# A change to a kernel

A Trainium2 kernel in raw Bass. Each change is traced through the code before it is run; then its result is given, and at the end why.

## The kernel

This version passes the check below. Parts that the changes do not touch are left out, as marked.

~~~python
from contextlib import ExitStack
import concourse.bass as bass
from concourse import mybir
F32 = mybir.dt.float32
BF16 = mybir.dt.bfloat16
I32 = mybir.dt.int32
ALU = mybir.AluOpType
ACT = mybir.ActivationFunctionType
AX = mybir.AxisListType
P = 128
D = 128
W = D + 1
EPS = 1e-5
BATCH = 7
SKIP = 1 << 17
DIGIT = 256
QUAD = 4
RING = 4
def graph_kernel(nc, x, src, dst, edge_weight, W_enc, b_enc, Wm1, bm1, Wm2, bm2, Wu, bu, gamma, beta,
                 W_out, b_out, W0, b0, W1, b1, fc0, bf0, fc1, bf1, out):
    N = x.shape[0]
    E = src.shape[0]
    T = -(-E // (P * 2 * BATCH)) * 2 * BATCH
    IT = T // (2 * BATCH)
    FULL = E // T
# ... lines 26 to 32 stand in the diff
    UNITS = -(-N // ROWS)
    LAST = N - ROWS
    assert T < DIGIT and N < DIGIT * DIGIT
    with ExitStack() as ctx:
        def sb(name, shape, dt=F32):
            return ctx.enter_context(nc.sbuf_tensor(name, shape, dt))
        def sem(name):
            return ctx.enter_context(nc.semaphore(name))
        def dram(name, shape):
            return nc.dram_tensor(name, shape, F32, kind="Internal").ap()
        msg_sum = dram("msg_sum", [TR, W])
        hop1 = dram("hop1", [TR, W])
        hop2 = dram("hop2", [TR, W])
# ... lines 46 to 51 left out
        before = sb("before", [P, P])
# ... lines 53 to 62 left out
        eps = sb("eps", [P, 1])
        zeros = sb("zeros", [P, ZROWS * W])
        nat = sb("nat", [P, 12, D])
        wT = sb("wT", [P, 9, D])
        gates = sb("gates", [P, 2, 64])
        cols = sb("cols", [P, 7])
        rows = sb("rows", [P, 7, D])
        bfs = sb("bfs", [P, 2])
# ... lines 71 to 75 left out
        raw = sb("raw", [P, 2, T], I32)
        raw_w = sb("raw_w", [P, T])
        edges = sb("edges", [P, T, 4])
# ... lines 79 to 83 left out
        class EdgeSet:
            def __init__(self, name):
                self.same = sb(f"{name}_same", [P, T])
                self.gat = sb(f"{name}_gat", [P, 2, T], I32)
                self.sca = sb(f"{name}_sca", [P, T], I32)
                self.hk = sb(f"{name}_hk", [P, 2])
                self.eq = sb(f"{name}_eq", [P, 4, P])
                self.widx = sb(f"{name}_widx", [P, 2], I32)
        by_dst_set = EdgeSet("dst")
        by_src_set = EdgeSet("src")
# ... lines 94 to 105 left out
        junk = sb("junk", [P, DIGIT])
# ... lines 107 to 111 left out
        st_gat = sb("st_gat", [P, 2, 2, BATCH], I32)
# ... lines 113 to 120 left out
        xin = sb("xin", [P, RING, QUAD, D])
        hin = sb("hin", [P, RING, QUAD, W])
        rin = sb("rin", [P, RING, QUAD, W])
# ... lines 124 to 139 stand in the diff
        s_load = sem("s_load")
        s_edge = sem("s_edge")
        s_fill = sem("s_fill")
        s_zero = sem("s_zero")
# ... lines 144 to 150 stand in the diff
        s_wm = sem("s_wm")
        s_wme = sem("s_wme")
# ... lines 153 to 155 left out
        def link(dve, ins):
            linked[0] += 1
            ins.then_inc(s_dve, 1)
            dve.wait_ge(s_dve, linked[0])
        s_waited = sem("s_waited")
        def own_wait(eng):
            eng.sem_inc(s_waited, 1)
# ... lines 163 to 165 left out
        class SortPass:
            def __init__(self, name):
                self.hot1 = sem(f"{name}_hot1")
                self.used1 = sem(f"{name}_used1")
                self.total = sem(f"{name}_total")
                self.based = sem(f"{name}_based")
                self.hot2 = sem(f"{name}_hot2")
                self.prefix = sem(f"{name}_prefix")
                self.ranked = sem(f"{name}_ranked")
                self.used2 = sem(f"{name}_used2")
                self.placed = sem(f"{name}_placed")
                self.staged = sem(f"{name}_staged")
                self.sent = [sem(f"{name}_sent{h}") for h in range(2)]
                self.loaded = sem(f"{name}_loaded")
                self.chain = sem(f"{name}_chain")
# ... lines 181 to 191 left out
        def make_hot(dve, target, digit, t):
            for j in range(BATCH):
                ins = dve.tensor_scalar(target[:, j, :], digits_b[:, :], digit[:, bass.ds(t + j, 1)], None,
# ... lines 195 to 235 left out
        def ranks_vector(dve, ph, i, h, first, low):
# ... lines 237 to 249 left out
            if low:
                done = i * 8 + h * 4
# ... lines 252 to 279 left out
        def sort_pool(pool, ph, target):
            pool.wait_ge(ph.placed, 2 * IT)
            def batch(i, h, first):
                t = i * (2 * BATCH) + h * BATCH
                if not first:
                    pool.wait_ge(ph.sent[h], i * (16 * BATCH))
                    own_wait(pool)
                pool.tensor_copy(pos[:, h, :], positions[:, bass.ds(t, BATCH)]).then_inc(ph.staged, 1)
                pool.tensor_copy(load4[:, h, :, :], edges[:, bass.ds(t, BATCH), :]).then_inc(ph.staged, 1)
                pool.wait_ge(ph.staged, i * 4 + 2 * h + 2)
                own_wait(pool)
                for j in range(BATCH):
                    pool.indirect_dma_start(
                        target, bass.IndirectOffsetOnAxis(ap=pos[:, h, j:j + 1], axis=0), load4[:, h, j, :],
                        None, bounds_check=P * T - 1, oob_is_err=False).then_inc(ph.sent[h], 16)
# ... lines 295 to 298 left out
                batch(i, 1, False)
        def sort_load(sp, ph, target):
# ... lines 301 to 314 stand in the diff
            link(dve, dve.tensor_scalar(tmp2[:, :], keyf[:, :], -1.0, head_row[:, 0:1], ALU.mult, ALU.add))
            link(dve, dve.tensor_tensor(tmp1[:, :], tmp1[:, :], tmp2[:, :], ALU.mult))
            link(dve, dve.tensor_tensor(tmp2[:, :], keyf[:, :], tmp1[:, :], ALU.add))
            link(dve, dve.scalar_tensor_tensor(out=tmp2[:, 0:T - 1], in0=es.same[:, 1:T], scalar=float(SKIP),
                                               in1=tmp2[:, 0:T - 1], op0=ALU.mult, op1=ALU.add))
            link(dve, dve.tensor_copy(tmp2[:, T - 1:T], tail_row[:, :]))
            link(dve, dve.tensor_copy(es.sca[:, :], tmp2[:, :]))
            link(dve, dve.tensor_copy(es.hk[:, 0:1], keyf[:, 0:1]))
# ... lines 323 to 351 stand in the diff
                self.sorting = sorting
                name = f"e{turn}"
                self.turn, self.es, self.table, self.gathers, self.layer = turn, es, table, gathers, layer
                self.n = BATCH * len(gathers)
                self.staged = sem(f"{name}_staged")
                self.gat = [sem(f"{name}_gat{h}") for h in range(2)]
                self.used = sem(f"{name}_used")
                if layer is not None:
                    self.turned = sem(f"{name}_turned")
                    self.copied = sem(f"{name}_copied")
                    self.mixed = sem(f"{name}_mixed")
                    self.added = sem(f"{name}_added")
                self.messages = sem(f"{name}_messages")
                self.chain = sem(f"{name}_chain")
                self.summed = sem(f"{name}_summed")
                self.sent = [sem(f"{name}_sent{h}") for h in range(2)]
                self.parts, self.joined, self.joinedc, self.stored = s_parts, s_joined, s_joinedc, s_stored
        def edge_pool(pool, ph):
            es = ph.es
            def gather(i, h, first):
                pool.wait_ge(ph.staged, i * 2 + h + 1)
                if not first:
                    pool.wait_ge(ph.used, i * 2 + h - 1)
                own_wait(pool)
                for g, (tab, row, c) in enumerate(ph.gathers):
                    for j in range(BATCH):
                        pool.indirect_dma_start(
                            got[:, h, g, j, 0:c], None, tab,
                            bass.IndirectOffsetOnAxis(ap=st_gat[:, h, g, j:j + 1], axis=0),
                            bounds_check=N - 1, oob_is_err=False).then_inc(ph.gat[h], 16)
# ... lines 382 to 404 left out
        def edge_tensor(pe, ph):
            es = ph.es
# ... lines 407 to 436 left out
            last.then_inc(ph.joined, 1)
# ... lines 438 to 440 left out
        def edge_scalar(act, ph):
            def batch(i, h, first):
                if ph.layer is not None:
                    for g in range(2):
# ... lines 445 to 447 left out
                        ins = act.activation(gT[:, g, :, :], turned[g], ACT.Copy).then_inc(ph.copied, 1)
                    act.wait_ge(ph.added, i * 2 + h + 1)
                    if not first:
                        act.wait_ge(ph.summed, i * 2 + h)
                    act.activation(msg[:, :, 0:D], pre[:, :, :], ACT.Relu).then_inc(ph.messages, 1)
                else:
                    act.wait_ge(ph.gat[h], i * (16 * ph.n) + 16 * ph.n)
                    if not first:
                        act.wait_ge(ph.summed, i * 2 + h)
                    for j in range(BATCH):
                        last = act.activation(msg[:, j, :], got[:, h, 0, j, :], ACT.Copy,
                                              scale=wcol[:, bass.ds(i * (2 * BATCH) + h * BATCH + j, 1)])
                    last.then_inc(ph.messages, 1)
            batch(0, 0, True)
            batch(0, 1, False)
# ... lines 463 to 474 stand in the diff
                    dve.wait_ge(ph.mixed, i * 2 + h + 1)
                    if not first:
                        dve.wait_ge(ph.messages, i * 2 + h)
                    dve.tensor_tensor(pre[:, :, :], mixed, ww[:, 7 * ph.layer + 2, :].unsqueeze(1)
                                      .to_broadcast([P, BATCH, D]), ALU.add).then_inc(ph.added, 1)
                dve.wait_ge(ph.messages, i * 2 + h + 1)
                dve.wait_ge(ph.gat[h], i * (16 * ph.n) + 16 * ph.n)
# ... lines 482 to 487 left out
                for j in range(BATCH):
                    last = run[:, 1 - h, BATCH - 1, :] if j == 0 else run[:, h, j - 1, :]
                    ins = dve.scalar_tensor_tensor(out=run[:, h, j, :], in0=last,
                                                   scalar=es.same[:, bass.ds(t + j, 1)], in1=msg[:, j, :],
                                                   op0=ALU.mult, op1=ALU.add)
                    ins.then_inc(ph.chain, 1)
                    dve.wait_ge(ph.chain, i * (2 * BATCH) + h * BATCH + j + 1)
                dve.sem_inc(ph.summed, 1)
                if ph.sorting is not None:
                    ranks_vector(dve, ph.sorting, i, h, i is 0, ph.layer == 0)
            link(dve, dve.memset(run[:, 1, BATCH - 1, :], 0.0))
            if ph.layer is not None:
# ... lines 500 to 507 stand in the diff
                batch(i, 0, False, True)
                batch(i, 1, False, True)
            batch(IT - 1, 0, False, False)
            batch(IT - 1, 1, False, False)
            dve.wait_ge(ph.joined, ph.turn + 1)
            dve.tensor_copy(merged[:, :, :], ps[:, 6, :].rearrange("p (b n) -> p b n", b=2)[:, :, 0:W])\
               .then_inc(ph.joinedc, 1)
        def edge_sync(sp, ph):
# ... lines 516 to 519 left out
            sp.wait_ge(ph.stored, 32 * (ph.turn + 1))
        class Unit:
            def __init__(self, i, c):
                self.round = i + c // RING
                self.slot = c % RING
                self.par = c % 2
                self.u = self.round * RING + self.slot
                self.looped = not isinstance(i, int)
                self.base = LAST if not self.looped and self.u == UNITS - 1 else self.u * ROWS
            def after(self, n):
                return self.looped or self.u >= n
        def in_step(eng, stages):
            depth = max(offset for offset, _ in stages)
            first = -(-depth // RING) + 1
            rounds = UNITS // RING
            def straight(steps):
                for s in steps:
                    for offset, stage in stages:
                        if 0 <= s - offset < UNITS:
                            stage(Unit(0, s - offset))
            straight(range(first * RING))
            with eng.Fori(first, rounds) as i:
                for k in range(RING):
                    for offset, stage in stages:
                        stage(Unit(i, k - offset))
            straight(range(rounds * RING, UNITS + depth))
        s_ab = [sem(f"s_ab{r}") for r in range(RING)]
        s_x = [sem(f"s_x{r}") for r in range(RING)]
        s_res = [sem(f"s_res{r}") for r in range(RING)]
        USES = [len(range(r, UNITS, RING)) for r in range(RING)]
        class DensePhase:
            def __init__(self, turn, a, b, target, layer, late_x, gated):
                name = f"d{turn}"
                self.a, self.b, self.target, self.layer, self.late_x = a, b, target, layer, late_x
                self.gated = gated
                self.turn = turn
                self.ab_before = 32 * (turn - 1)
                self.x_before = 16 * max(0, turn - 2)
                self.turned = sem(f"{name}_turned")
                self.copied = sem(f"{name}_copied")
                self.mixed = sem(f"{name}_mixed")
                if not gated:
                    self.stats = sem(f"{name}_stats")
# ... lines 563 to 569 stand in the diff
                    self.std2 = sem(f"{name}_std2")
                    self.recip2 = sem(f"{name}_recip2")
                    self.added = sem(f"{name}_added")
                if turn == 2:
                    self.turned2 = sem(f"{name}_turned2")
                    self.copied2 = sem(f"{name}_copied2")
# ... lines 576 to 588 stand in the diff
            def x_ready(self, t):
                return (t.round + 1) * 16 + self.x_before * USES[t.slot]
            def res_stored(self, t):
                return t.round * 16 + 16 * (self.turn - 1) * USES[t.slot]
        d1 = DensePhase(1, (x, xin, D), (msg_sum, rin, W), n1_table, 0, False, False)
        d2 = DensePhase(2, (n1_table, hin, D), (msg_sum, rin, W), x1_table, 1, (x, xin), False)
        d3 = DensePhase(3, (hop1, hin, W), (hop2, rin, W), out, None, (x1_table, xin), True)
        def node_rows(tab, base, c):
            return tab[bass.ds(base, ROWS), 0:c].rearrange("(p j) c -> p j c", j=QUAD)
        def dense_sync(sp, ph):
            def load(t):
                if t.after(RING):
                    sp.wait_ge(ph.turned, t.u * 2 - (RING - 1) * 2)
                    if ph.gated:
                        own_wait(sp)
                        sp.wait_ge(ph.degrees, t.u - (RING - 1))
                own_wait(sp)
                for tab, tile, c in (ph.a, ph.b):
                    sp.dma_start(tile[:, t.slot, :, 0:c], node_rows(tab, t.base, c)).then_inc(s_ab[t.slot], 16)
            def load_x(t):
                if t.after(RING):
                    sp.wait_ge(ph.added, t.u - (RING - 1))
                own_wait(sp)
                tab, tile = ph.late_x
                sp.dma_start(tile[:, t.slot, :, :], node_rows(tab, t.base, D)).then_inc(s_x[t.slot], 16)
            def store(t):
                sp.wait_ge(ph.done, t.u + 1)
                if not t.looped and t.u == UNITS - 1:
                    r = (UNITS - 2) % RING
                    sp.wait_ge(s_res[r], 16 * ph.turn * USES[r])
                own_wait(sp)
                sp.dma_start(node_rows(ph.target, t.base, D), res[:, t.slot, :, :]).then_inc(s_res[t.slot], 16)
            if ph.turn == 1:
                in_step(sp, [(0, load), (7, store)])
# ... lines 623 to 629 stand in the diff
            return ps[:, bank, :].rearrange("p (j e) -> p j e", j=QUAD)
        def turn_quad(pe, bank, tile):
# ... lines 632 to 637 stand in the diff
                if t.after(1):
                    pe.wait_ge(ph.copied, t.u * (2 if ph.gated else 3))
                turn_quad(pe, 0, ph.a[1][:, t.slot]).then_inc(ph.turned, 1)
                last = turn_quad(pe, 1, ph.b[1][:, t.slot])
                if not ph.gated:
                    last = pe.transpose(ps[0:QUAD, 2, 0:P], rin[:, t.slot, :, D], ident[:, :])
# ... lines 644 to 652 stand in the diff
                    pe.matmul(acc[:, j * P:(j + 1) * P], aT[:, t.par, 1, j, :], ww[:, 7 * ph.layer + 5, :],
                              start=False, stop=False, skip_group_check=True)
                pe.matmul(acc, cntT[0:5, t.par, :], bias5[:, ph.layer, :, :], start=False, stop=True,
# ... lines 656 to 667 stand in the diff
                if t.after(1):
                    pe.wait_ge(ph.copied2, t.u)
                turn_quad(pe, 5, n2[:, t.par]).then_inc(ph.turned2, 1)
            def products2(t):
                pe.wait_ge(ph.copied2, t.u + 1)
                if t.after(2):
                    pe.wait_ge(ph.added, t.u - 1)
                acc = ps[:, 6 + t.par, :]
# ... lines 676 to 688 left out
        def dense_scalar(act, ph):
            def copies(t):
                for g in range(2):
# ... lines 692 to 694 left out
                    act.activation(aT[:, t.par, g, :, :], quad(g), ACT.Copy).then_inc(ph.copied, 1)
                if not ph.gated:
# ... lines 697 to 829 stand in the diff
        e2 = EdgePhase(2, by_src_set, hop1, [(x1_table, 1, D)], None, None)
        e3 = EdgePhase(3, by_src_set, hop2, [(hop1, 1, W)], None, None)
# ... lines 832 to 837 stand in the diff
                         (nat[:, 1:5, :].rearrange("p (l a) k -> p l (a k)", l=2), Wm1.rearrange("l o k -> o l k")),
                         (nat[:, 5:9, :].rearrange("p (l a) k -> p l (a k)", l=2), Wu.rearrange("l o k -> o l k")),
# ... lines 840 to 852 left out
                         (rows[:, 6, 64:D], flat(fc1.rearrange("a b -> (a b)"), 64)),
                         (bfs[:, 0:1], flat(bf0, 1)), (bfs[:, 1:2], flat(bf1, 1))):
# ... lines 855 to 869 stand in the diff
            sort_load(sp, low_pass, by_low)
# ... lines 871 to 879 left out
        def _(pool):
# ... lines 881 to 897 left out
            pool.wait_ge(s_zero2, 16 * 2 * ZDMAS)
# ... lines 899 to 904 stand in the diff
            act.activation(wT[:, :, :], ps[:, 0:3, :].rearrange("p b n -> p (b n)")[:, 0:9 * D]
# ... lines 906 to 917 left out
        def _(pe):
# ... lines 919 to 930 left out
            for l in range(2):
                front = nat[:, 0, :] if l == 0 else scaleL[:, 0, :]
                shift = colsB[:, l, :]
# ... lines 934 to 940 left out
                product(7 * l + 6, [(colsB[:, 3 + l, :], ua)])
# ... lines 942 to 948 stand in the diff
            pe.wait_ge(high_pass.used1, 2 * IT)
            pe.sem_inc(high_pass.total, 1)
            dense_tensor(pe, d1)
# ... lines 952 to 967 stand in the diff
            dve.wait_ge(s_const, 5)
# ... lines 969 to 981 left out
            for l in range(2):
                last = dve.tensor_tensor(resid[:, l, :], ident[:, :], wT[:, 4 + 2 * l, :], ALU.add)
# ... lines 984 to 987 left out
            for l in range(2):
                link(dve, dve.tensor_tensor(bias5[:, l, :, :], ident[0:5, 0:QUAD].unsqueeze(2)
                                            .to_broadcast([5, QUAD, D]),
                                            ww[0:5, 7 * l + 6, :].unsqueeze(1).to_broadcast([5, QUAD, D]), ALU.mult))
# ... lines 992 to 1012 stand in the diff
            bases_vector(dve, low_pass, counts)
# ... lines 1014 to 1020 left out
            dve.wait_ge(high_pass.loaded, 16)
# ... lines 1022 to 1028 stand in the diff
_INS = ["x", "src", "dst", "edge_weight", "L0_gnn_W_enc", "L0_gnn_b_enc", "L0_gnn_Wm1", "L0_gnn_bm1",
        "L0_gnn_Wm2", "L0_gnn_bm2", "L0_gnn_Wu", "L0_gnn_bu", "L0_gnn_gamma", "L0_gnn_beta", "L0_gnn_W_out",
# ... lines 1031 to 1051 left out
~~~

## The check

Each version is built for the chip and then run in the instruction-level simulator with its race detector on. The run must end, and the outputs must be finite and agree with the reference within bounds. A version can fail by a data race, a semaphore race, a deadlock, NaN or inf, wrong values, a read of memory that it has not written, or a refusal by the build. The simulator fills memory that was never written with NaN and refuses most reads of bytes that still belong to an earlier tile.

## Change 1, to the kernel above

~~~diff
--- before.py
+++ after.py
@@ -26,7 +26,7 @@
     REST = E - FULL * T
     HEAD = N + 1
     TAIL = HEAD + P
-    ZROWS = 33
+    ZROWS = 16
     TR = -(-(TAIL + P) // (P * ZROWS)) * P * ZROWS
     ZDMAS = TR // (P * ZROWS)
     ROWS = QUAD * P
@@ -124,16 +124,19 @@
         res = sb("res", [P, RING, QUAD, D])
         aT = sb("aT", [P, 2, 2, QUAD, P])
         cntT = sb("cntT", [5, 2, P])
-        stats = sb("stats", [P, 2, 2, QUAD, 6])
-        mv = sb("mv", [P, 2, 2, QUAD, 2])
-        sd = sb("sd", [P, 2, 2, QUAD])
-        rstd = sb("rstd", [P, 2, 2, QUAD])
+        stats = sb("stats", [P, 2, RING, QUAD, 6])
+        mv = sb("mv", [P, 2, RING, QUAD, 2])
+        sd = sb("sd", [P, 2, RING, QUAD])
+        rstd = sb("rstd", [P, 2, RING, QUAD])
+        shift = sb("shift", [P, RING, QUAD])
         n2 = sb("n2", [P, 2, QUAD, D])
         n2T = sb("n2T", [P, 2, QUAD, P])
-        vout = sb("vout", [P, 2, QUAD, D])
+        vout = sb("vout", [P, RING, QUAD, D])
         dg = sb("dg", [P, RING, 4, QUAD, 2])
-        yy = sb("yy", [P, 2, 3, QUAD, D])
-        tt = sb("tt", [P, 2, 3, QUAD, 2])
+        yy = sb("yy", [P, RING, 2, QUAD, D])
+        tt = sb("tt", [P, RING, 3, QUAD, 2])
+        wfc = sb("wfc", [P, 2])
+        cfc = sb("cfc", [P, 2])
         b3f = sb("b3f", [1, 3, D])
         b3b = sb("b3b", [1, 3, QUAD, D], BF16)
         ps = ctx.enter_context(nc.psum_tensor("ps", [P, 8, 512], F32))
@@ -144,7 +147,6 @@
         s_zero2 = sem("s_zero2")
         s_c0 = sem("s_c0")
         s_const = sem("s_const")
-        s_constd = sem("s_constd")
         s_wt = sem("s_wt")
         s_wte = sem("s_wte")
         s_wd = sem("s_wd")
@@ -301,14 +303,9 @@
             for h in range(2):
                 sp.wait_ge(ph.sent[h], 16 * BATCH * IT)
             sp.dma_start(edges[:, :, :], target.rearrange("(p t) c -> p t c", t=T)).then_inc(ph.loaded, 16)
-        class SetPrep:
-            def __init__(self, name):
-                self.diag = sem(f"{name}_diag")
-                self.keys = sem(f"{name}_keys")
-                self.masked = sem(f"{name}_masked")
-                self.count = sem(f"{name}_count")
-        dst_prep, src_prep = SetPrep("dprep"), SetPrep("sprep")
-        def prep_vector(dve, es, ph):
+        prep_diag, prep_keys, prep_masked, prep_count = (sem("prep_diag"), sem("prep_keys"), sem("prep_masked"),
+                                                         sem("prep_count"))
+        def prep_vector(dve, es, turn):
             link(dve, dve.memset(es.same[:, 0:1], 0.0))
             link(dve, dve.tensor_tensor(es.same[:, 1:T], keyf[:, 0:T - 1], keyf[:, 1:T], ALU.is_equal))
             link(dve, dve.tensor_scalar(tmp1[:, :], keyf[:, :], keyf[:, 0:1], None, ALU.is_equal))
@@ -323,29 +320,29 @@
             link(dve, dve.tensor_copy(es.hk[:, 1:2], keyf[:, T - 1:T]))
             for b in range(2):
                 dve.tensor_scalar(merge_d[:, b, :], ident[:, :], es.hk[:, b:b + 1], None,
-                                  ALU.mult).then_inc(ph.diag, 1)
-            dve.wait_ge(ph.keys, 1)
+                                  ALU.mult).then_inc(prep_diag, 1)
+            dve.wait_ge(prep_keys, turn + 1)
             for a in range(2):
                 for b in range(2):
                     link(dve, dve.tensor_scalar(es.eq[:, 2 * a + b, :], ps[:, 6, b * P:(b + 1) * P],
                                                 es.hk[:, a:a + 1], None, ALU.is_equal))
                     earlier = upto if (a, b) == (0, 1) else before
                     dve.tensor_tensor(merge_f[:, 2 * a + b, :], es.eq[:, 2 * a + b, :], earlier[:, :],
-                                      ALU.mult).then_inc(ph.masked, 1)
-            dve.wait_ge(ph.count, 1)
+                                      ALU.mult).then_inc(prep_masked, 1)
+            dve.wait_ge(prep_count, turn + 1)
             link(dve, dve.tensor_scalar(merge_w[:, :], ps[:, 6, 2 * P:2 * P + 2], 0.0, float(SKIP), ALU.is_gt, ALU.mult))
             link(dve, dve.tensor_tensor(es.widx[:, :], merge_w[:, :], es.hk[:, :], ALU.add))
-        def prep_tensor(pe, es, ph):
-            pe.wait_ge(ph.diag, 2)
+        def prep_tensor(pe, es, turn):
+            pe.wait_ge(prep_diag, turn * 2 + 2)
             for b in range(2):
                 last = pe.matmul(ps[:, 6, b * P:(b + 1) * P], ones[:, :], merge_d[:, b, :], start=True, stop=True)
-            last.then_inc(ph.keys, 1)
-            pe.wait_ge(ph.masked, 4)
+            last.then_inc(prep_keys, 1)
+            pe.wait_ge(prep_masked, turn * 4 + 4)
             for b in range(2):
                 for a in range(2):
                     last = pe.matmul(ps[:, 6, 2 * P + b:2 * P + b + 1], merge_f[:, 2 * a + b, :], ones[:, 0:1],
                                      start=(a == 0), stop=(a == 1))
-            last.then_inc(ph.count, 1)
+            last.then_inc(prep_count, 1)
         s_parts, s_joined, s_joinedc, s_stored = sem("parts"), sem("joined"), sem("joinedc"), sem("stored")
         class EdgePhase:
             def __init__(self, turn, es, table, gathers, layer, sorting):
@@ -463,12 +460,14 @@
             with act.Fori(1, IT) as i:
                 batch(i, 0, False)
                 batch(i, 1, False)
+        def stage_gather(dve, ph, i, h):
+            t = i * (2 * BATCH) + h * BATCH
+            dve.tensor_copy(st_gat[:, h, 0:len(ph.gathers), :],
+                            ph.es.gat[:, 2 - len(ph.gathers):2, bass.ds(t, BATCH)]).then_inc(ph.staged, 1)
         def edge_vector(dve, ph):
             es = ph.es
             def stage(i, h):
-                t = i * (2 * BATCH) + h * BATCH
-                dve.tensor_copy(st_gat[:, h, 0:len(ph.gathers), :],
-                                es.gat[:, 2 - len(ph.gathers):2, bass.ds(t, BATCH)]).then_inc(ph.staged, 1)
+                stage_gather(dve, ph, i, h)
             def batch(i, h, first, ahead):
                 t = i * (2 * BATCH) + h * BATCH
                 if ph.layer is not None:
@@ -500,8 +499,9 @@
                 link(dve, dve.memset(msg[:, :, D:W], 1.0))
             elif ph.gathers[0][2] == D:
                 link(dve, dve.memset(got[:, :, 0, :, D:W], 1.0))
-            stage(0, 0)
-            stage(0, 1)
+            if ph.turn:
+                stage(0, 0)
+                stage(0, 1)
             batch(0, 0, True, True)
             batch(0, 1, False, True)
             with dve.Fori(1, IT - 1) as i:
@@ -563,7 +563,7 @@
                     self.var = sem(f"{name}_var")
                     self.std = sem(f"{name}_std")
                     self.recip = sem(f"{name}_recip")
-                    self.norm = sem(f"{name}_norm")
+                    self.shifted = sem(f"{name}_shifted")
                 if turn > 1:
                     self.stats2 = sem(f"{name}_stats2")
                     self.var2 = sem(f"{name}_var2")
@@ -576,13 +576,17 @@
                     self.mixed2 = sem(f"{name}_mixed2")
                 if gated:
                     self.degrees = sem(f"{name}_degrees")
+                    self.deg_chain = sem(f"{name}_deg_chain")
                     self.scaled = sem(f"{name}_scaled")
+                    self.gate_chain = sem(f"{name}_gate_chain")
                     self.gate = sem(f"{name}_gate")
                     self.gate_open = sem(f"{name}_gate_open")
-                    self.deg_chain = sem(f"{name}_deg_chain")
+                    self.biased = sem(f"{name}_biased")
+                    self.clipped = sem(f"{name}_clipped")
                     self.joined = sem(f"{name}_joined")
                     self.summed = sem(f"{name}_summed")
-                    self.ca = sem(f"{name}_ca")
+                else:
+                    self.norm = sem(f"{name}_norm")
                 self.done = self.norm if turn == 1 else sem(f"{name}_done")
             def ab_ready(self, t):
                 return (t.round + 1) * 32 + self.ab_before * USES[t.slot]
@@ -623,7 +627,7 @@
             elif ph.turn == 2:
                 in_step(sp, [(0, load), (5, load_x), (11, store)])
             else:
-                in_step(sp, [(0, load), (2, load_x), (8, store)])
+                in_step(sp, [(0, load), (4, load_x), (12, store)])
             for r in range(RING):
                 sp.wait_ge(s_res[r], 16 * ph.turn * USES[r])
         def quad(bank):
@@ -632,6 +636,8 @@
             for j in range(QUAD):
                 last = pe.transpose(quad(bank)[:, j, :], tile[:, j, 0:D], ident[:, :])
             return last
+        def product_bank(ph, t):
+            return 3 + (t.par if ph.turn == 2 else t.slot)
         def dense_tensor(pe, ph):
             def transposes(t):
                 pe.wait_ge(s_ab[t.slot], ph.ab_ready(t))
@@ -644,9 +650,10 @@
                 last.then_inc(ph.turned, 1)
             def products(t):
                 pe.wait_ge(ph.copied, t.u * 3 + 3)
-                if t.after(2):
-                    pe.wait_ge(ph.norm, t.u - 1)
-                acc = ps[:, 3 + t.par, :]
+                keep = 2 if ph.turn == 2 else RING
+                if t.after(keep):
+                    pe.wait_ge(ph.norm, t.u - keep + 1)
+                acc = ps[:, product_bank(ph, t), :]
                 for j in range(QUAD):
                     pe.matmul(acc[:, j * P:(j + 1) * P], aT[:, t.par, 0, j, :], ww[:, 7 * ph.layer + 3, :],
                               start=(j == 0), stop=False, skip_group_check=True)
@@ -656,12 +663,15 @@
                           skip_group_check=True).then_inc(ph.mixed, 1)
             def gated_products(t):
                 pe.wait_ge(ph.copied, t.u * 2 + 2)
-                if t.after(2):
-                    pe.wait_ge(ph.scaled, t.u - 1)
+                if t.after(RING):
+                    pe.wait_ge(ph.gate, t.u - RING + 1)
                 for j in range(QUAD):
                     for g in range(2):
-                        last = pe.matmul(ps[:, 3 + t.par, j * P + 64 * g:j * P + 64 * (g + 1)],
-                                         aT[:, t.par, g, j, :], gates[:, g, :], start=True, stop=True)
+                        pe.matmul(ps[:, product_bank(ph, t), j * P + 64 * g:j * P + 64 * (g + 1)],
+                                  aT[:, t.par, g, j, :], gates[:, g, :], start=True, stop=True)
+                        col = t.slot * 2 * QUAD + 2 * j + g
+                        last = pe.matmul(ps[:, 7, col:col + 1], aT[:, t.par, g, j, :], wfc[:, g:g + 1],
+                                         start=True, stop=True)
                 last.then_inc(ph.mixed, 1)
             def transposes2(t):
                 pe.wait_ge(ph.norm, t.u + 1)
@@ -697,133 +707,159 @@
                     act.activation(cntT[0:QUAD, t.par, :], ps[0:QUAD, 2, 0:P], ACT.Copy).then_inc(ph.copied, 1)
             def deviation(t):
                 act.wait_ge(ph.var, t.u + 1)
-                act.activation(sd[:, 0, t.par, :], mv[:, 0, t.par, :, 1], ACT.Sqrt,
+                act.activation(sd[:, 0, t.slot, :], mv[:, 0, t.slot, :, 1], ACT.Sqrt,
                                bias=eps[:, 0:1]).then_inc(ph.std, 1)
             def copies2(t):
                 act.wait_ge(ph.turned2, t.u + 1)
                 if t.after(2):
                     act.wait_ge(ph.mixed2, t.u - 1)
                 act.activation(n2T[:, t.par, :, :], quad(5), ACT.Copy).then_inc(ph.copied2, 1)
-            def gates_(t):
+            def first_norm(t):
+                if ph.turn == 1:
+                    if t.after(RING):
+                        act.wait_ge(s_res[t.slot], ph.res_stored(t))
+                    target = res[:, t.slot]
+                else:
+                    if t.after(2):
+                        act.wait_ge(ph.turned2, t.u - 1)
+                    target = n2[:, t.par]
+                act.wait_ge(ph.shifted, t.u + 1)
+                for j in range(QUAD):
+                    last = act.activation(target[:, j, :], quad(product_bank(ph, t))[:, j, :], ACT.Identity,
+                                          bias=shift[:, t.slot, j:j + 1], scale=rstd[:, 0, t.slot, j:j + 1])
+                last.then_inc(ph.norm, 1)
+            def open_gates(t):
+                if t.par == 0:
+                    return
                 act.wait_ge(ph.gate, t.u + 1)
-                act.activation(tt[:, t.par, 1, :, :], tt[:, t.par, 0, :, :], ACT.Sigmoid).then_inc(ph.gate_open, 1)
+                for slot in (t.slot - 1, t.slot):
+                    act.activation(tt[:, slot, 1, :, :], tt[:, slot, 0, :, :], ACT.Sigmoid).then_inc(ph.gate_open, 1)
+            def clip(t):
+                act.wait_ge(ph.biased, t.u + 1)
+                act.activation(yy[:, t.slot, 0], yy[:, t.slot, 1], ACT.Relu).then_inc(ph.clipped, 1)
             def deviation2(t):
                 act.wait_ge(ph.var2, t.u + 1)
-                act.activation(sd[:, 1, t.par, :], mv[:, 1, t.par, :, 1], ACT.Sqrt,
+                act.activation(sd[:, 1, t.slot, :], mv[:, 1, t.slot, :, 1], ACT.Sqrt,
                                bias=eps[:, 0:1]).then_inc(ph.std2, 1)
+            def deviations2(t):
+                if t.par == 0:
+                    return
+                act.wait_ge(ph.var2, t.u + 1)
+                for slot in (t.slot - 1, t.slot):
+                    act.activation(sd[:, 1, slot, :], mv[:, 1, slot, :, 1], ACT.Sqrt,
+                                   bias=eps[:, 0:1]).then_inc(ph.std2, 1)
             if ph.turn == 1:
-                in_step(act, [(0, copies), (2, deviation)])
+                in_step(act, [(0, copies), (2, deviation), (3, first_norm)])
             elif ph.turn == 2:
-                in_step(act, [(0, copies), (2, deviation), (4, copies2), (6, deviation2)])
+                in_step(act, [(0, copies), (3, first_norm), (2, deviation), (4, copies2), (6, deviation2)])
             else:
-                in_step(act, [(0, copies), (2, gates_), (3, deviation2)])
+                in_step(act, [(0, copies), (3, open_gates), (4, clip), (7, deviations2)])
         def dense_vector(dve, ph):
             def moments(k, t, value, s_stats, s_var):
                 for j in range(QUAD):
-                    last = dve.bn_stats(stats[:, k, t.par, j, :], value[:, j, :])
+                    last = dve.bn_stats(stats[:, k, t.slot, j, :], value[:, j, :])
                 last.then_inc(s_stats, 1)
                 dve.wait_ge(s_stats, t.u + 1)
                 own_wait(dve)
                 for j in range(QUAD):
-                    last = dve.bn_aggr(mv[:, k, t.par, j, :], stats[:, k, t.par, j, :])
+                    last = dve.bn_aggr(mv[:, k, t.slot, j, :], stats[:, k, t.slot, j, :])
                 last.then_inc(s_var, 1)
-            def normalise(k, t, value, target, s_recip):
-                dve.reciprocal(rstd[:, k, t.par, :], sd[:, k, t.par, :]).then_inc(s_recip, 1)
-                dve.wait_ge(s_recip, t.u + 1)
-                for j in range(QUAD):
-                    last = dve.tensor_scalar(target[:, j, :], value[:, j, :], mv[:, k, t.par, j, 0:1],
-                                             rstd[:, k, t.par, j:j + 1], ALU.subtract, ALU.mult)
-                return last
             def first_moments(t):
                 dve.wait_ge(ph.mixed, t.u + 1)
-                moments(0, t, quad(3 + t.par), ph.stats, ph.var)
-            def first_norm(t):
-                if ph.turn == 1:
-                    if t.after(RING):
-                        dve.wait_ge(s_res[t.slot], ph.res_stored(t))
-                    target = res[:, t.slot]
-                else:
-                    if t.after(2):
-                        dve.wait_ge(ph.turned2, t.u - 1)
-                    target = n2[:, t.par]
+                moments(0, t, quad(product_bank(ph, t)), ph.stats, ph.var)
+            def first_scales(t):
                 dve.wait_ge(ph.std, t.u + 1)
-                normalise(0, t, quad(3 + t.par), target, ph.recip).then_inc(ph.norm, 1)
+                dve.reciprocal(rstd[:, 0, t.slot, :], sd[:, 0, t.slot, :]).then_inc(ph.recip, 1)
+                dve.wait_ge(ph.recip, t.u + 1)
+                dve.scalar_tensor_tensor(out=shift[:, t.slot, :], in0=mv[:, 0, t.slot, :, 0], scalar=-1.0,
+                                         in1=rstd[:, 0, t.slot, :], op0=ALU.mult, op1=ALU.mult)\
+                   .then_inc(ph.shifted, 1)
             def residual(t):
                 dve.wait_ge(s_x[t.slot], ph.x_ready(t))
                 dve.wait_ge(ph.mixed2, t.u + 1)
-                if t.after(2):
-                    dve.wait_ge(ph.done, t.u - 1)
-                dve.tensor_tensor(vout[:, t.par, :, :], quad(6 + t.par), xin[:, t.slot, :, :],
+                if t.after(RING):
+                    dve.wait_ge(ph.done, t.u - RING + 1)
+                dve.tensor_tensor(vout[:, t.slot, :, :], quad(6 + t.par), xin[:, t.slot, :, :],
                                   ALU.add).then_inc(ph.added, 1)
                 dve.wait_ge(ph.added, t.u + 1)
-                moments(1, t, vout[:, t.par], ph.stats2, ph.var2)
+                moments(1, t, vout[:, t.slot], ph.stats2, ph.var2)
             def last_norm(t):
                 if t.after(RING):
                     dve.wait_ge(s_res[t.slot], ph.res_stored(t))
                 dve.wait_ge(ph.std2, t.u + 1)
-                normalise(1, t, vout[:, t.par], res[:, t.slot], ph.recip2).then_inc(ph.done, 1)
-            DEGREE_STEPS, GATE_STEPS = 5, 3
-            def step(t, steps, signal, n, ins):
-                ins.then_inc(signal, 1)
-                dve.wait_ge(signal, t.u * steps + n)
+                dve.reciprocal(rstd[:, 1, t.slot, :], sd[:, 1, t.slot, :]).then_inc(ph.recip2, 1)
+                dve.wait_ge(ph.recip2, t.u + 1)
+                for j in range(QUAD):
+                    last = dve.tensor_scalar(res[:, t.slot, j, :], vout[:, t.slot, j, :], mv[:, 1, t.slot, j, 0:1],
+                                             rstd[:, 1, t.slot, j:j + 1], ALU.subtract, ALU.mult)
+                last.then_inc(ph.done, 1)
+            TINY = 1.1754944e-38
             def degrees(t):
                 dve.wait_ge(s_ab[t.slot], ph.ab_ready(t))
                 deg = dg[:, t.slot]
-                dve.tensor_copy(deg[:, 0, :, 0], hin[:, t.slot, :, D])
-                step(t, DEGREE_STEPS, ph.deg_chain, 1, dve.tensor_copy(deg[:, 0, :, 1], rin[:, t.slot, :, D]))
-                step(t, DEGREE_STEPS, ph.deg_chain, 2,
-                     dve.tensor_scalar(deg[:, 1], deg[:, 0], 0.0, None, ALU.is_gt))
-                step(t, DEGREE_STEPS, ph.deg_chain, 3,
-                     dve.tensor_tensor(deg[:, 2], deg[:, 0], deg[:, 1], ALU.mult))
-                step(t, DEGREE_STEPS, ph.deg_chain, 4,
-                     dve.scalar_tensor_tensor(out=deg[:, 3], in0=deg[:, 2], scalar=1.0, in1=deg[:, 1],
-                                              op0=ALU.add, op1=ALU.subtract))
-                step(t, DEGREE_STEPS, ph.deg_chain, 5, dve.reciprocal(deg[:, 0], deg[:, 3]))
-                dve.tensor_tensor(deg[:, 2], deg[:, 0], deg[:, 1], ALU.mult).then_inc(ph.degrees, 1)
-            def wide(row):
-                return rows[:, row, :].unsqueeze(1).to_broadcast([P, QUAD, D])
+                for g, tile in enumerate((hin, rin)):
+                    last = dve.tensor_scalar(deg[:, 0, :, g], tile[:, t.slot, :, D], TINY, None, ALU.max)
+                last.then_inc(ph.deg_chain, 1)
+                dve.wait_ge(ph.deg_chain, t.u * 2 + 1)
+                dve.reciprocal(deg[:, 1], deg[:, 0]).then_inc(ph.deg_chain, 1)
+                dve.wait_ge(ph.deg_chain, t.u * 2 + 2)
+                dve.scalar_tensor_tensor(out=deg[:, 2], in0=deg[:, 0], scalar=TINY, in1=deg[:, 1], op0=ALU.is_gt,
+                                         op1=ALU.mult).then_inc(ph.degrees, 1)
             def halves(v):
                 return v.rearrange("p j (g c) -> p (j g) c", g=2)
             def each(v):
                 return v.rearrange("p j g -> p (j g)").unsqueeze(2).to_broadcast([P, 2 * QUAD, 64])
             def hops(t):
-                y = yy[:, t.par]
                 dve.wait_ge(ph.degrees, t.u + 1)
                 dve.wait_ge(ph.mixed, t.u + 1)
-                if t.after(2):
-                    dve.wait_ge(ph.joined, t.u - 1)
-                dve.tensor_tensor(halves(y[:, 0]), ps[:, 3 + t.par, :].rearrange("p (m c) -> p m c", c=64),
+                if t.after(RING):
+                    dve.wait_ge(ph.summed, t.u - RING + 1)
+                dve.tensor_tensor(halves(yy[:, t.slot, 0]),
+                                  ps[:, product_bank(ph, t), :].rearrange("p (m c) -> p m c", c=64),
                                   each(dg[:, t.slot, 2]), ALU.mult).then_inc(ph.scaled, 1)
-                dve.wait_ge(ph.scaled, t.u + 1)
-                step(t, GATE_STEPS, ph.ca, 1, dve.tensor_tensor(y[:, 1], y[:, 0], wide(5), ALU.add))
-                step(t, GATE_STEPS, ph.ca, 2, dve.tensor_tensor(y[:, 0], y[:, 1], wide(6), ALU.mult))
-                step(t, GATE_STEPS, ph.ca, 3,
-                     dve.tensor_reduce(tt[:, t.par, 2].rearrange("p j g -> p (j g)"), halves(y[:, 0]), AX.X,
-                                       ALU.add))
-                dve.tensor_tensor(tt[:, t.par, 0], tt[:, t.par, 2],
-                                  bfs[:, :].unsqueeze(1).to_broadcast([P, QUAD, 2]), ALU.add).then_inc(ph.gate, 1)
+                dve.tensor_tensor(tt[:, t.slot, 2].rearrange("p j g -> p (j g)"),
+                                  ps[:, 7, t.slot * 2 * QUAD:(t.slot + 1) * 2 * QUAD],
+                                  dg[:, t.slot, 2].rearrange("p j g -> p (j g)"), ALU.mult)\
+                   .then_inc(ph.gate_chain, 1)
+                dve.wait_ge(ph.gate_chain, t.u + 1)
+                dve.tensor_tensor(tt[:, t.slot, 0], tt[:, t.slot, 2],
+                                  cfc[:, :].unsqueeze(1).to_broadcast([P, QUAD, 2]), ALU.add).then_inc(ph.gate, 1)
+            def gate_negative(t):
+                dve.wait_ge(ph.clipped, t.u + 1)
+                dve.wait_ge(ph.gate_open, t.u + 1)
+                dve.scalar_tensor_tensor(out=halves(yy[:, t.slot, 1]), in0=halves(yy[:, t.slot, 1]), scalar=0.0,
+                                         in1=each(tt[:, t.slot, 1]), op0=ALU.min, op1=ALU.mult)\
+                   .then_inc(ph.joined, 1)
             def join(t):
-                y = yy[:, t.par]
-                dve.wait_ge(s_x[t.slot], ph.x_ready(t))
-                dve.scalar_tensor_tensor(out=y[:, 2], in0=y[:, 1], scalar=0.0, in1=xin[:, t.slot], op0=ALU.max,
-                                         op1=ALU.add).then_inc(ph.added, 1)
-                dve.wait_ge(ph.gate_open, t.u + 1)
-                dve.scalar_tensor_tensor(out=halves(y[:, 0]), in0=halves(y[:, 1]), scalar=0.0,
-                                         in1=each(tt[:, t.par, 1]), op0=ALU.min, op1=ALU.mult)\
-                   .then_inc(ph.joined, 1)
                 dve.wait_ge(ph.joined, t.u + 1)
                 dve.wait_ge(ph.added, t.u + 1)
-                if t.after(2):
-                    dve.wait_ge(ph.done, t.u - 1)
-                dve.tensor_tensor(vout[:, t.par], y[:, 2], y[:, 0], ALU.add).then_inc(ph.summed, 1)
+                if t.after(RING):
+                    dve.wait_ge(ph.done, t.u - RING + 1)
+                dve.tensor_tensor(vout[:, t.slot], yy[:, t.slot, 0], yy[:, t.slot, 1], ALU.add)\
+                   .then_inc(ph.summed, 1)
                 dve.wait_ge(ph.summed, t.u + 1)
-                moments(1, t, vout[:, t.par], ph.stats2, ph.var2)
+                moments(1, t, vout[:, t.slot], ph.stats2, ph.var2)
             if ph.turn == 1:
-                in_step(dve, [(2, first_moments), (3, first_norm)])
+                in_step(dve, [(3, first_scales), (2, first_moments)])
             elif ph.turn == 2:
-                in_step(dve, [(2, first_moments), (3, first_norm), (6, residual), (7, last_norm)])
+                in_step(dve, [(3, first_scales), (2, first_moments), (7, last_norm), (6, residual)])
             else:
-                in_step(dve, [(0, degrees), (2, hops), (3, join), (4, last_norm)])
+                in_step(dve, [(0, degrees), (2, hops), (9, last_norm), (5, gate_negative), (6, join)])
+        def dense_pool(pool, ph):
+            def bias(t):
+                pool.wait_ge(ph.scaled, t.u + 1)
+                own_wait(pool)
+                pool.tensor_tensor(yy[:, t.slot, 1], yy[:, t.slot, 0],
+                                   rows[:, 5, :].unsqueeze(1).to_broadcast([P, QUAD, D]),
+                                   ALU.add).then_inc(ph.biased, 1)
+            def add_x(t):
+                pool.wait_ge(s_x[t.slot], ph.x_ready(t))
+                own_wait(pool)
+                pool.wait_ge(ph.clipped, t.u + 1)
+                own_wait(pool)
+                pool.tensor_tensor(yy[:, t.slot, 0], yy[:, t.slot, 0], xin[:, t.slot], ALU.add)\
+                    .then_inc(ph.added, 1)
+            in_step(pool, [(3, bias), (5, add_x)])
         zeros_b = sb("zeros_b", [P, 2 * DIGIT], BF16)
         e0 = EdgePhase(0, by_dst_set, msg_sum, [(x, 0, D), (x, 1, D)], 0, low_pass)
         e1 = EdgePhase(1, by_dst_set, msg_sum, [(n1_table, 0, D), (n1_table, 1, D)], 1, high_pass)
@@ -832,6 +868,11 @@
         block = ctx.enter_context(nc.Block())
         @block.sync
         def _(sp):
+            sp.wait_ge(s_fill, 4)
+            for t, s in ((raw[:, 0, :], src), (raw[:, 1, :], dst), (raw_w[:, :], edge_weight)):
+                sp.dma_start(t[0:FULL, :], s[0:FULL * T].rearrange("(p t) -> p t", t=T)).then_inc(s_edge, 16)
+                sp.dma_start(t[FULL:FULL + 1, 0:REST], s[FULL * T:E].rearrange("(a t) -> a t", a=1))\
+                  .then_inc(s_edge, 16)
             n = 0
             for t, s in ((nat[:, 0, :], W_enc), (nat[:, 9, :], W_out),
                          (nat[:, 10:12, :], Wm2.rearrange("l o k -> o l k")),
@@ -855,15 +896,15 @@
                 sp.dma_start(t, s).then_inc(s_load, 16)
                 n += 1
             assert n == LOADS + 1
-            sp.wait_ge(s_fill, 3)
-            for t, s in ((raw[:, 0, :], src), (raw[:, 1, :], dst), (raw_w[:, :], edge_weight)):
-                sp.dma_start(t[0:FULL, :], s[0:FULL * T].rearrange("(p t) -> p t", t=T)).then_inc(s_edge, 16)
-                sp.dma_start(t[FULL:FULL + 1, 0:REST], s[FULL * T:E].rearrange("(a t) -> a t", a=1))\
-                  .then_inc(s_edge, 16)
-            for k, tab in enumerate((msg_sum, hop1, hop2)):
-                v = tab.rearrange("(p a j) c -> p a (j c)", p=P, j=ZROWS)
-                for a in range(ZDMAS):
-                    sp.dma_start(v[:, a, :], zeros[:, :]).then_inc(s_zero if k == 0 else s_zero2, 16)
+            def zero(tab, a, signal):
+                sp.dma_start(tab.rearrange("(p a j) c -> p a (j c)", p=P, j=ZROWS)[:, a, :], zeros[:, :])\
+                  .then_inc(signal, 16)
+            for a in range(ZDMAS):
+                zero(msg_sum, a, s_zero)
+            for a in range(ZDMAS):
+                sp.wait_ge(e0.summed, a + 2)
+                zero(hop1, a, s_zero2)
+                zero(hop2, a, s_zero2)
             edge_sync(sp, e0)
             dense_sync(sp, d1)
             sp.sem_inc(s_whole, 1)
@@ -899,6 +940,7 @@
             edge_pool(pool, e2)
             pool.wait_ge(s_whole, 3)
             edge_pool(pool, e3)
+            dense_pool(pool, d3)
         @block.scalar
         def _(act):
             act.wait_ge(s_wt, 1)
@@ -942,7 +984,7 @@
             product(14, [(scaleL[:, 1, :], wT[:, 8, :])])
             product(15, [(colsB[:, 2, :], wT[:, 8, :])]).then_inc(s_wm, 1)
             pe.wait_ge(s_wdone, 1)
-            prep_tensor(pe, by_dst_set, dst_prep)
+            prep_tensor(pe, by_dst_set, 0)
             totals_tensor(pe, low_pass)
             bases_tensor(pe, low_pass)
             edge_tensor(pe, e0)
@@ -952,16 +994,25 @@
             bases_tensor(pe, high_pass)
             edge_tensor(pe, e1)
             dense_tensor(pe, d2)
-            prep_tensor(pe, by_src_set, src_prep)
+            prep_tensor(pe, by_src_set, 1)
             edge_tensor(pe, e2)
             edge_tensor(pe, e3)
             dense_tensor(pe, d3)
         @block.vector
         def _(dve):
-            dve.memset(zeros[:, :], 0.0).then_inc(s_constd, 1)
+            dve.memset(zeros[:, :], 0.0).then_inc(s_fill, 1)
             dve.memset(raw[:, 0, :], N).then_inc(s_fill, 1)
             dve.memset(raw[:, 1, :], N).then_inc(s_fill, 1)
             dve.memset(raw_w[:, :], 0.0).then_inc(s_fill, 1)
+            dve.wait_ge(s_edge, 16 * 6)
+            link(dve, dve.memset(edges[:, :, 3], 0.0))
+            link(dve, dve.tensor_copy(edges[:, :, 0], raw[:, 0, :]))
+            link(dve, dve.tensor_scalar(edges[:, :, 1], raw[:, 1, :], float(N - 1), None, ALU.min))
+            link(dve, dve.tensor_copy(edges[:, :, 2], raw_w[:, :]))
+            for k in range(2):
+                link(dve, dve.tensor_scalar(by_dst_set.gat[:, k, :], raw[:, k, :], float(N - 1), None, ALU.min))
+            for h in range(2):
+                stage_gather(dve, e0, 0, h)
             dve.memset(eps[:, :], EPS)
             dve.memset(zeros_b[:, :], 0.0)
             dve.memset(cntT[:, :, :], 1.0)
@@ -992,21 +1043,21 @@
                 link(dve, dve.scalar_tensor_tensor(
                     out=bias5[:, l, :, :], in0=ww[0:5, 7 * l + 4, :].unsqueeze(1).to_broadcast([5, QUAD, D]),
                     scalar=ident[0:5, QUAD:QUAD + 1], in1=bias5[:, l, :, :], op0=ALU.mult, op1=ALU.add))
+            for g in range(2):
+                half = slice(64 * g, 64 * (g + 1))
+                link(dve, dve.tensor_tensor_reduce(junk[:, 0:64], gates[:, g, :], rows[:, 6, half], 1.0, 0.0,
+                                                   ALU.mult, ALU.add, wfc[:, g:g + 1]))
+                link(dve, dve.tensor_tensor_reduce(junk[:, 0:64], rows[:, 5, half], rows[:, 6, half], 1.0, 0.0,
+                                                   ALU.mult, ALU.add, cfc[:, g:g + 1]))
+            link(dve, dve.tensor_tensor(cfc[:, :], cfc[:, :], bfs[:, :], ALU.add))
             link(dve, dve.tensor_copy(b3f[:, 0, :], ww[0:1, 15, :]))
             for k in range(3):
                 link(dve, dve.tensor_copy(b3b[:, k, :, :], b3f[:, k, :].unsqueeze(1).to_broadcast([1, QUAD, D])))
                 if k < 2:
                     link(dve, dve.tensor_tensor(b3f[:, k + 1, :], b3f[:, k, :], b3b[:, k, 0, :], ALU.subtract))
             dve.sem_inc(s_wdone, 1)
-            dve.wait_ge(s_edge, 16 * 6)
-            link(dve, dve.memset(edges[:, :, 3], 0.0))
-            link(dve, dve.tensor_copy(edges[:, :, 0], raw[:, 0, :]))
-            link(dve, dve.tensor_scalar(edges[:, :, 1], raw[:, 1, :], float(N - 1), None, ALU.min))
-            link(dve, dve.tensor_copy(edges[:, :, 2], raw_w[:, :]))
-            for k in range(2):
-                link(dve, dve.tensor_scalar(by_dst_set.gat[:, k, :], raw[:, k, :], float(N - 1), None, ALU.min))
             link(dve, dve.tensor_copy(keyf[:, :], raw[:, 1, :]))
-            prep_vector(dve, by_dst_set, dst_prep)
+            prep_vector(dve, by_dst_set, 0)
             digits(dve, digit_next, 8)
             digits(dve, digit_f, 0)
             totals_vector(dve, low_pass)
@@ -1022,7 +1073,7 @@
             link(dve, dve.tensor_copy(keyf[:, :], edges[:, :, 0]))
             link(dve, dve.tensor_copy(by_src_set.gat[:, 1, :], edges[:, :, 1]))
             link(dve, dve.tensor_copy(wcol[:, :], edges[:, :, 2]))
-            prep_vector(dve, by_src_set, src_prep)
+            prep_vector(dve, by_src_set, 1)
             edge_vector(dve, e2)
             edge_vector(dve, e3)
             dense_vector(dve, d3)
~~~

### Trace

1. The diff, in order:
- `ZROWS` goes from 33 to 16, which changes `TR` and `ZDMAS`.
- `stats`, `mv`, `sd`, `rstd`, `vout`, `yy`, `tt` become `RING`-deep; `shift`, `wfc`, `cfc` are new; `s_constd` is removed.
- `prep_*` semaphores are shared by two turns.
- `stage_gather` is hoisted, and turn 0 is staged early.
- `shifted`, `biased`, `clipped`, `gate_chain` are added; `norm` exists only when ungated.
- The d3 stage offsets change; `product_bank` gives banks 3 to 6 by slot in turns 1 and 3.
- `gated_products` adds one-column matmuls into PSUM bank 7.
- ACT takes `first_norm`, `clip` and the paired `open_gates` and `deviations2`; Pool takes `bias` and `add_x`.
- Edge loads go first on SP, and hop zeroing is spread over e0.
- `wfc` and `cfc` are computed in the setup.

2. Zeroing. The tile is [P, 16*129], and the view "(p a j)" with j=16 matches it. The zeros memset now increments `s_fill`, and SP waits for 4, which is all four memsets, so both the zeros and the raw fills have landed. For the hops, SP waits `e0.summed >= a + 2`. The total is 2*IT, so ZDMAS + 1 must not exceed 2*IT. N and E are not printed, so this cannot be decided. Nothing printed makes e0's batches depend on SP after the `s_zero` DMAs, so no cycle is visible. Pool still waits `s_zero2` at 16*2*ZDMAS, the full count.

3. Early staging. DVE waits `s_edge` 96 (6 DMAs of 16), fills `by_dst_set.gat` through `link`, then stages h=0 and h=1, giving `e0.staged` = 2. `if ph.turn:` skips the same two for turn 0, so batch counts are unchanged. SP needs only `s_fill` to issue the loads, and those memsets stand before the DVE wait. There is no deadlock.

4. Shared prep semaphores. Turn 0: diag 2, keys 1, masked 4, count 1. Turn 1 waits diag 4, keys 2, masked 8, count 2. Turn 1 increments begin after turn 0 is consumed on both engines. This closes.

5. Setup sums. `wfc[k,g]` sums gates[k,g,c]*fc_g[c], and `cfc` sums b_g*fc_g plus `bfs`. Since the hop scale multiplies the product before the bias, the gate becomes scale*(a·wfc)+cfc, algebraically the old value. The waits covering the loads of `gates` and `rows` before this point are left out, so that is not judged.

6. d1 and d2. PE writes bank 3+slot in turn 1. DVE statistics read it, `shifted` follows, and only then does ACT read it. PE returns after `norm >= u-3`. For u=4 that wait is 1, so unit 0 is finished. In turn 2, `keep` = 2 with banks 3 and 4: u=2 waits norm 1. `Identity` with scale rstd and bias -mean*rstd equals (v-mean)*rstd. ACT guards `res` by `s_res` and `n2` by `turned2`. These close.

7. Degrees. Chain values per unit are 2u+1 and 2u+2. A zero degree becomes TINY, its reciprocal is about 8.5e37 and finite, and is_gt gives 0, so the scale is 0. For a positive degree it is 1/deg. No inf.

8. Paired stages. `open_gates` at unit 1 waits gate 2 and opens slots 0 and 1; `gate_negative(0)` waits for 1. It sits at step 5, while unit 1's opening is at step 4 and needs `hops(1)` at step 3. `deviations2(1)` is at ACT step 8 and needs `join(1)` at DVE step 7; `last_norm(0)` is at step 9. No cycle in the middle: `last_norm(s-9)` needs ACT step at most s-1. In the tail an odd UNITS would strand the last unit; UNITS is not printed, so that remains conditional.

9. `yy` ownership in d3. For u=4, `hops` waits summed 1, so `join(0)` has read both planes. Pool `bias` waits scaled 5 and writes plane 1. ACT clip waits `biased`, then overwrites plane 0. Pool adds x after `clipped`, DVE takes the minimum after `clipped` and `gate_open`, and `join` waits both results. `xin` is refilled after `added >= u-3`. Pool touches only SBUF, which is legal. Every element's writers are ordered.

10. PSUM in d3. The writes of `gated_products` are
`pe.matmul(ps[:, product_bank(ph, t), ...` and
`col = t.slot * 2 * QUAD + 2 * j + g` into `ps[:, 7, col:col + 1]`.
Unit 0 writes bank 3 and bank 7 columns 0-7; unit 1 writes bank 4 and bank 7 columns 8-15; unit 2 columns 16-23; unit 3 columns 24-31; unit 4 returns to columns 0-7. The bytes of unit 4 are guarded: `if t.after(RING): pe.wait_ge(ph.gate, t.u - RING + 1)` asks for gate 1, which follows DVE's reads of unit 0. No accumulation spans these start=True, stop=True matmuls, so cleared written-bits lose nothing.

11. Is the bank itself guarded between neighbours? DVE in `hops(0)` waits `mixed >= 1`, reads bank 3, and then reads `ps[:, 7, 0:8]`. PE, after unit 0's last matmul, needs for unit 1 only `copied >= 4` from ACT; `after(4)` is false. ACT's copies of unit 1 wait on transposes, not on `hops(0)`. So PE may write bank 7 columns 8-15 across all 128 partitions while DVE reads columns 0-7 of bank 7. For u=10, PE waits gate 7, so units 0-6 are read; DVE may still be reading units 7, 8 or 9 from bank 7. The last units look the same. Up to three units share the bank with no ordering.

12. The Trainium skill's page "PSUM — Partial Sum Buffer" states that a TensorE write and a VectorE read in one bank and quadrant at once raise PSUM_COLLISION, even at disjoint columns, and asks for guarding by bank and quadrant. The ring of columns protects bytes and not the bank. The old gated phase put each unit in bank 3+par and waited `scaled >= u-1` before reuse, so its product writes never entered a bank still being read. The main products here still follow that, through banks 3 to 6; only bank 7 does not.

13. Weighing. The parity and ZDMAS risks depend on unprinted sizes. The bank 7 sharing is on printed lines and holds at every size: no semaphore path leads from `hops(t)` to `gated_products(t+1)`. The expected first failure is the race detector reporting a bank conflict between PE's gate column matmuls and DVE's read in d3. The remaining doubt is whether the two accesses are judged by bank or only by bytes.

Verdict before the run: it fails with a data race (chance of passing: 36 in 100).

### Result

The version failed with a data race.

~~~text
PsumBankConflict: PSUM bank conflict (core 0): DVE READ(ps) and the earlier PE WRITE(ps) both use PSUM bank 7, partitions 0-31, and nothing orders them: the earlier instruction is PE instruction #7458 and engine DVE is only synchronized with PE instructions through #7446.
Prior Instruction I-5771 :  PE Matmult out=[dt.float32@ps_set+3593:[[4096, 128], [1, 1]]] in=[dt.float32@wfc_set+1:[[2, 128], [1, 1]], dt.float32@aT_set+1536:[[2048, 128], [1, 128]]] start_tensor_calc=True stop_tensor_calc=True tile_size=(128, 128) tile_position=(0, 0) 
Current Instruction I-9072 : DVE TensorTensor out=[dt.float32@tt_set+16:[[96, 128], [1, 8]]] in=[dt.float32@ps_set+3584:[[4096, 128], [1, 8]], dt.float32@dg_set+16:[[128, 128], [1, 8]]] op=AluOpType.mult  update:S[d3_gate_chain]++1
~~~

## Trying a fix

Step 11 found it: DVE's read at 3584 is `hops(0)`, PE's write at 3593 is unit 1's bank 7 column 9. Alternating banks 2 and 7 with `gate >= t.u - 1` keeps overlap. Step 9's `hops(4)` also waits on `join(0)`, later on DVE in step 6; `hops` must follow `join`.

~~~diff
--- before.py
+++ after.py
@@ -664,6 +664,6 @@
             def gated_products(t):
                 pe.wait_ge(ph.copied, t.u * 2 + 2)
-                if t.after(RING):
-                    pe.wait_ge(ph.gate, t.u - RING + 1)
+                if t.after(2):
+                    pe.wait_ge(ph.gate, t.u - 1)
                 for j in range(QUAD):
                     for g in range(2):
@@ -671,5 +671,5 @@
                                   aT[:, t.par, g, j, :], gates[:, g, :], start=True, stop=True)
                         col = t.slot * 2 * QUAD + 2 * j + g
-                        last = pe.matmul(ps[:, 7, col:col + 1], aT[:, t.par, g, j, :], wfc[:, g:g + 1],
+                        last = pe.matmul(ps[:, 2 + 5 * t.par, col:col + 1], aT[:, t.par, g, j, :], wfc[:, g:g + 1],
                                          start=True, stop=True)
                 last.then_inc(ph.mixed, 1)
@@ -819,5 +819,5 @@
                                   each(dg[:, t.slot, 2]), ALU.mult).then_inc(ph.scaled, 1)
                 dve.tensor_tensor(tt[:, t.slot, 2].rearrange("p j g -> p (j g)"),
-                                  ps[:, 7, t.slot * 2 * QUAD:(t.slot + 1) * 2 * QUAD],
+                                  ps[:, 2 + 5 * t.par, t.slot * 2 * QUAD:(t.slot + 1) * 2 * QUAD],
                                   dg[:, t.slot, 2].rearrange("p j g -> p (j g)"), ALU.mult)\
                    .then_inc(ph.gate_chain, 1)
@@ -845,5 +845,5 @@
                 in_step(dve, [(3, first_scales), (2, first_moments), (7, last_norm), (6, residual)])
             else:
-                in_step(dve, [(0, degrees), (2, hops), (9, last_norm), (5, gate_negative), (6, join)])
+                in_step(dve, [(0, degrees), (9, last_norm), (5, gate_negative), (6, join), (2, hops)])
         def dense_pool(pool, ph):
             def bias(t):
~~~

Neighbouring units now use different gate banks, and `gate >= t.u - 1` proves unit t-2's read finished before its bank is rewritten. The gated phase leaves bank 2 free in the printed code. With `hops` last, `summed` for unit u-4 is already issued in that step, and the other engines' needs lie one step back. The left-out PE stage offsets and an odd `UNITS`, which would strand the paired stages, remain risks; passing is likely. Chance of passing: 83 in 100.

The patched version passed the check.

The run confirms that the two gate banks and the new stage order together pass; neither of the two was run alone, and no chip ran them. The patch cures both faults. It gives up PE's four-unit lead: the main products in banks 3 to 6 now also wait for unit t-2. "The other engines' needs lie one step back" is too broad: `degrees` waits for `load` of its own step. The left-out PE offsets were not shown, and an odd `UNITS` would still leave `gate_negative` waiting at the last unit, because `open_gates` returns there without an increment.

## Why change 1 failed

The deciding rule comes from the message and from the Trainium skill's PSUM page: a TensorE write and a VectorE read must not overlap in one bank and quadrant, whatever their columns.

Before the change there was no one-column `wfc` matmul. The products alternated banks 3 and 4 behind `scaled`, so PE returned to a bank only after DVE had read it.

The second fault has its own rule: an engine runs its stages in listed order, so a wait cannot be met by an increment that the same engine issues later. No message reported it, because the run ended at the bank conflict.

By the skill page a chip would be harmed if the accesses overlap: PSUM_COLLISION, status 1004, wrong reads. Not run.

The trace in hindsight. Steps 10 to 12 decided it, and they hold: the column ring guards bytes only. The result settles step 13's doubt: the detector judges by bank, since the two accesses share no column. Steps 8 and 9 missed the deadlock: step 8 finds no cycle in the middle, and step 9 takes the `summed` wait of `hops(4)` as met by `join(0)` without checking the order of the stage list. Step 2's ZDMAS bound and step 8's odd `UNITS` rested on sizes not printed. The patched version keeps both pieces of code and passes, so neither fails at the checked size. Step 5 left the load waits for `gates` and `rows` to unprinted lines, and step 11's claim about ACT's copies rests partly on them too.

To carry over. When a change packs several in-flight units' small matmul outputs into column slots of one PSUM bank, check that each TensorE write is ordered, before or after, against every VectorE or ScalarE access anywhere in that bank and quadrant, not just in its own columns. When a wait is met by the same engine, check that the increment comes earlier in that engine's order.
